# A change to a kernel

A Trainium2 kernel in raw Bass. Each change is traced through the code before it is run; then its result is given, and at the end why.

## The inputs

From the reference program:

~~~python
kernel_name = 'mk_adaln_ffn_d1_seqx_r4_a2b83c'
_drawn_inputs = setup_inputs
def setup_inputs(seed: int=0):
    np.random.seed(seed)
    _w = jnp.asarray
    def _rec_inputs():
        import jax
        import jax.numpy as jnp
        _rk = jax.random.key(seed)
        x = -7.109e-05 + 0.9999 * jax.random.normal(jax.random.fold_in(_rk, 1), (32, 64, 512), jnp.float32)
        _lenS = 64 - jax.random.randint(jax.random.fold_in(_rk, 7), (32,), 0, max(1, 64 // 4) + 1, jnp.int32)
        _lenS2 = 64 - jax.random.randint(jax.random.fold_in(_rk, 8), (32,), 0, max(1, 64 // 4) + 1, jnp.int32)
        itok_B_1_198 = jax.random.randint(jax.random.fold_in(_rk, 11), (32,), 1, 199, jnp.int32)
        return (x, itok_B_1_198)
    x, itok_B_1_198 = _rec_inputs()
    def _L0_cond_setup():
        import jax, jax.numpy as jnp
        import numpy as np
        B, C, T = (128, 64, 512)
        S, D = (200, 64)
        key = jax.random.key(seed)
        k1, k2, k3 = jax.random.split(key, 3)
        x = jax.random.normal(k1, (B, C, T), dtype=jnp.float32)
        conditions = jax.random.randint(k2, (B,), 0, S, dtype=jnp.int64)
        weights = jax.random.normal(k3, (S, C, D), dtype=jnp.float32) / jnp.sqrt(jnp.float32(C))
        return {'x': x, 'conditions': conditions, 'weights': weights}
    _L0_cond_all = _L0_cond_setup()
    _L0_cond_in = {k: v for k, v in _L0_cond_all.items() if k in ('weights',)}
    del _L0_cond_all
    def _L0_ffn_setup():
        import jax, jax.numpy as jnp
        import numpy as np
        E = 8
        CAPACITY_FACTOR = 1.25
        B, T, H, I = (4, 256, 512, 352)
        key = jax.random.key(seed)
        k0, k1, k2, k3, k4 = jax.random.split(key, 5)
        x = jax.random.normal(k0, (B, T, H), jnp.float32)
        Wr = jax.random.normal(k1, (E, H), jnp.float32) * 0.02
        Wg = jax.random.normal(k2, (E, I, H), jnp.float32) * 0.02
        Wu = jax.random.normal(k3, (E, I, H), jnp.float32) * 0.02
        Wd = jax.random.normal(k4, (E, H, I), jnp.float32) * 0.02
        return {'x': x, 'Wr': Wr, 'Wg': Wg, 'Wu': Wu, 'Wd': Wd}
    _L0_ffn_all = _L0_ffn_setup()
    _L0_ffn_in = {k: v for k, v in _L0_ffn_all.items() if k in ('Wr', 'Wg', 'Wu', 'Wd')}
    del _L0_ffn_all
    return {'x': x, 'itok_B_1_198': itok_B_1_198, 'L0_cond_weights': _L0_cond_in['weights'], 'L0_ffn_Wr': _L0_ffn_in['Wr'], 'L0_ffn_Wg': _L0_ffn_in['Wg'], 'L0_ffn_Wu': _L0_ffn_in['Wu'], 'L0_ffn_Wd': _L0_ffn_in['Wd']}
def setup_inputs(seed=0):
    import zlib
    import numpy as np
    out = dict(_drawn_inputs(seed))
    spreads = {}
    factors = {'L0_cond_weights': 4.589,
     'L0_ffn_Wr': 5.386,
     'L0_ffn_Wg': 4.656,
     'L0_ffn_Wu': 4.544,
     'L0_ffn_Wd': 4.542}
    for name, (base, spread) in spreads.items():
        noise = np.random.default_rng([zlib.crc32(name.encode()), seed]).standard_normal(out[name].shape)
        drawn = base * np.exp(spread * noise) if base else spread * noise
        out[name] = jnp.asarray(drawn.astype(out[name].dtype))
    for name, factor in factors.items():
        out[name] = (out[name] * factor).astype(out[name].dtype)
    return out
~~~

## The kernel

This version passes the check below. Parts that the changes do not touch are left out, as marked.

~~~python
from contextlib import ExitStack
import concourse.bass as bass
from concourse import mybir
B, C, D, H = 32, 64, 64, 512
N = B * D
S = 200
E, I = 8, 352
# ... lines 8 to 14 stand in the diff
IP = KI * P
IR = I - (KI - 1) * P
TPE = CAP // P
NT = E * TPE
A = TOP * TT
CQ = P // B
CP = C // CQ
FAR = 100000
UNIT = [(k * 2 * I, (k + 1) * 2 * I) for k in range(KH)] + [(KH * 2 * I, KH * 2 * I + KI * H)]
NU = len(UNIT)
# ... lines 25 to 41 stand in the diff
AHEAD = TPE
# ... lines 43 to 48 stand in the diff
ALU = mybir.AluOpType
# ... lines 50 to 56 stand in the diff
        def sb(name, shape, dt=F32):
# ... lines 58 to 75 stand in the diff
        row_i = sb("row_i", [P, 1], I32)
        part_i = sb("part_i", [P, 1], I32)
# ... lines 78 to 95 stand in the diff
        more = sb("more", [1, E], U16)
        rk = sb("rk", [P, E, A])
        warm = rk[:, :, :].rearrange("p e a -> p (e a)").bitcast(BF16)
        r1 = sb("r1", [P, A])
        over = sb("over", [P, A])
# ... lines 101 to 110 stand in the diff
        src_row = sb("src_row", [P, NT], U32)
        dst_row = sb("dst_row", [P, NT], U32)
        raw = sb("raw", [P, WC])
        whi = sb("whi", [P, 2, WC], F32R)
        wlo = sb("wlo", [P, 2, WC], F32R)
        xhi = sb("xhi", [P, 3, H], F32R)
        xlo = sb("xlo", [P, 3, H], F32R)
        g_sb = sb("g_sb", [P, I])
        h_sb = sb("h_sb", [P, IP])
# ... lines 120 to 139 stand in the diff
        warm_clear = sem("warm_clear")
        cond_in = sem("cond_in")
        wr_in = sem("wr_in")
        x_in = [sem(f"x_in{m}") for m in range(NM)]
# ... lines 144 to 163 stand in the diff
        oh_ok = sem("oh_ok")
        rank_ps = sem("rank_ps")
        more_ok = sem("more_ok")
        slot_ok = sem("slot_ok")
        what_ok = sem("what_ok")
# ... lines 169 to 177 stand in the diff
        raw_in = [sem(f"raw_in{u}") for u in range(NU)]
        whi_ok = sem("whi_ok")
        wlo0_ok = sem("wlo0_ok")
        wlo_ok = sem("wlo_ok")
        xg_in = [sem(f"xg_in{t}") for t in range(TPE)]
# ... lines 183 to 191 left out
        hlo_ok = sem("hlo_ok")
        y_ps = sem("y_ps")
        y_ok = sem("y_ok")
        y_out = [sem(f"y_out{t}") for t in range(TPE)]
        block = ctx.enter_context(nc.Block())
# ... lines 197 to 205 stand in the diff
            return tile(i, s) if isinstance(i, int) else FIRST
        def expert(i, s):
            return i * (PASS // TPE) + s // TPE
        def half_of(s):
            return (s // TPE) % 2
        def gate_up_banks(i, s):
            return bank[3:5] if known(i, s) == 1 else bank[5:7]
        def x_buffer(s):
            return 2 if s % TPE == TPE - 1 else s % TPE % 2
        def passed_over(eng, i, s, full, short):
            more_there = eng.value_load(more[0:1, bass.ds(expert(i, s), 1)])
# ... lines 217 to 236 left out
        def tile_before(eng, i, s, do):
            if s % TPE == 0:
# ... lines 239 to 242 left out
        def _(sp):
            def load_x(m):
                js = slice(m * 2, m * 2 + 2)
                sp.dma_start(x_sb[:, js, :], x_t[:, js, :]).then_inc(x_in[m], 16)
            sp.dma_start(condb[:, :], cond[:, :]).then_inc(cond_in, 16)
            load_x(0)
            load_x(1)
            sp.dma_start(wr_sb[:, :, :], wr[:, :, :]).then_inc(wr_in, 16)
# ... lines 251 to 264 stand in the diff
                    sp.dma_start(raw[:, a:b], wgu[bass.ds(e, 1), u * P:(u + 1) * P, :]
                                 .rearrange("o p i -> (o p) i")).then_inc(raw_in[u], 16)
                else:
                    full = (KI - 1) * P
                    sp.dma_start(raw[:, a:a + (KI - 1) * H].rearrange("p (c h) -> p c h", c=KI - 1),
                                 wd[bass.ds(e, 1), 0:full, :]
# ... lines 271 to 277 stand in the diff
            def init_out(q):
                for m in range(q * XR // 2, (q + 1) * XR // 2):
                    sp.wait_ge(x_in[m], 16)
                sp.dma_start(out_t[:, q * XR:(q + 1) * XR, :],
# ... lines 282 to 288 stand in the diff
                             xf_sb[:, bass.ds(m * 2, 2), :]).then_inc(xf_out, 16)
            for j in range(TT - 2, TT):
                sp.wait_ge(xf_ok, j + 1)
                sp.dma_start(xf_t[:, j:j + 1, :], xf_sb[:, j:j + 1, :]).then_inc(xf_out, 16)
            sp.wait_ge(xg_in[0], 16)
            for u in range(NU):
                sp.wait_ge(wlo0_ok, u + 1)
                load_unit(1, u)
            for t in range(AHEAD):
                sp.wait_ge(xg_in[t], 16)
            for q in range(EARLY_OUT, TT // XR):
                init_out(q)
            sp.dma_start(out[N:N + CAP, :].rearrange("(t p) h -> p t h", p=P),
                         x_sb[:, 0:TPE, :]).then_inc(out_init, 16)
            with sp.Fori(2, E) as e:
                for u in range(NU):
                    sp.wait_ge(wlo_ok, (e - 2) * NU + u + 1)
                    load_unit(e, u)
            for t in range(TPE):
                sp.wait_ge(y_out[t], 16 * E)
        @block.gpsimd
        def _(pool):
            nc.gpsimd.iota(row_i[:, :], [[0, 1]], base=0,
                           channel_multiplier=1).then_inc(consts, 1)
            nc.gpsimd.memset(ident[:, :], 0.0).then_inc(consts, 1)
            pool.wait_ge(consts, 2)
            nc.gpsimd.affine_select(out=ident[:, :], in_=ident[:, :], compare_op=ALU.not_equal,
                                    fill=1.0, base=0, pattern=[[-1, P]],
                                    channel_multiplier=1).then_inc(consts, 1)
            pool.wait_ge(cidx_ok, 1)
            nc.gpsimd.indirect_dma_start(
                out=wsel_sb[:, :], out_offset=None, in_=wcond[:, :],
                in_offset=bass.IndirectOffsetOnAxis(ap=cidx[:, 0:1], axis=0),
            ).then_inc(wsel_in, 16)
            nc.gpsimd.memset(upper[:, :], 1.0).then_inc(consts, 1)
            nc.gpsimd.memset(carry[:, :, :], 1.0).then_inc(consts, 1)
            pool.wait_ge(consts, IDENT + 2)
            nc.gpsimd.affine_select(out=upper[:, :], in_=upper[:, :], compare_op=ALU.is_ge,
                                    fill=0.0, base=0, pattern=[[1, P]],
                                    channel_multiplier=-1).then_inc(consts, 1)
            nc.gpsimd.memset(carry[:, :, 0:1], 0.0).then_inc(consts, 1)
# ... lines 330 to 349 stand in the diff
                if n >= TPE:
                    pool.wait_ge(y_ok, n - TPE + 1)
                nc.gpsimd.indirect_dma_start(
                    out=xg[:, n % TPE, :], out_offset=None, in_=xf_dram[:, :],
                    in_offset=bass.IndirectOffsetOnAxis(ap=src_row[:, n:n + 1], axis=0),
                ).then_inc(xg_in[n % TPE], 16)
            def scatter(n):
                if n % TPE == 0 and n > 0:
                    for q in range(TPE):
                        pool.wait_ge(y_out[q], 16 * (n // TPE))
                pool.wait_ge(y_ok, n + 1)
                nc.gpsimd.indirect_dma_start(
                    out=out[:, :], in_=y_sb[:, n % TPE, :], in_offset=None,
                    out_offset=bass.IndirectOffsetOnAxis(ap=dst_row[:, n:n + 1], axis=0),
                    compute_op=ALU.add,
                ).then_inc(y_out[n % TPE], 16)
# ... lines 366 to 368 left out
            for n in range(NT):
                if n + AHEAD < NT:
                    gather(n + AHEAD)
                if n == HELD:
                    pool.wait_ge(out_init, 16 * (TT // XR + 1))
                if n >= HELD:
                    for scattered in range(0 if n == HELD else n, n + 1):
# ... lines 376 to 406 stand in the diff
                nc.scalar.activation(xhi[:, x_buffer(s), :], ps_xT[:, :],
                                     ACT.Copy).then_inc(xhi_ok, n)
            def next_w_high(i, s):
                if 1 <= known(i, s) <= NT - TPE:
                    w_high((s - 1) % NU, ((s - 1) // NU + 1) % 2, expert(i, s - 1) + 1)
            def y_scale(i, s, n):
                act.wait_ge(y_ps, tile(i, s) + 1)
                if known(i, s) >= TPE:
                    act.wait_ge(y_out[s % TPE], expert(i, s) * 16)
                gates = xg[:, s % TPE, bass.ds(H + expert(i, s), 1)]
                nc.scalar.activation(y_sb[:, s % TPE, :], ps_y[s % 2][:, :], ACT.Copy,
                                     scale=gates).then_inc(y_ok, n)
            def step(i, s, n):
# ... lines 420 to 427 left out
                nc.scalar.activation(hhi[:, x_buffer(s), :], ps_hT[:, 0:IP],
                                     ACT.Copy).then_inc(hhi_ok, n)
                if known(i, s) > 0:
                    tile_before(act, i, s, y_scale)
            act.wait_ge(consts, IDENT)
            nc.scalar.activation(g_sb[:, 0:1], ident[:, 0:1], ACT.Silu).then_inc(silu_warm, 1)
            x_high(0, 0, 1)
            act.wait_ge(silu_warm, 1)
            act.wait_ge(more_ok, 1)
# ... lines 437 to 439 left out
        def _(dve):
            nc.vector.memset(warm[:, :], 0.0).then_inc(warm_clear, 1)
            dve.wait_ge(consts, 1)
            nc.vector.tensor_scalar(part_i[:, :], row_i[:, :], CQ - 1, None,
# ... lines 444 to 448 left out
            nc.vector.tensor_scalar(cidx[:, :], condb[:, :], float(CQ), part[:, :], ALU.mult,
                                    ALU.add).then_inc(cidx_ok, 1)
            nc.vector.memset(ohp[:, :, 0:1], 0.0).then_inc(oh_clear, 1)
            nc.vector.memset(raw[IR:P, DOWN + (KI - 1) * H:WC], 0.0).then_inc(pad_ok, 1)
            chain = [0]
            def link(ins):
# ... lines 455 to 540 stand in the diff
                                    ALU.arith_shift_right)
# ... lines 542 to 566 stand in the diff
                                           ALU.mult)
            dve.wait_ge(lists_ok, 1)
            link(nc.vector.tensor_scalar(odd[:, :], src_row[:, :], 1, C, ALU.logical_shift_right,
                                         ALU.bitwise_and))
# ... lines 571 to 582 stand in the diff
                dve.wait_ge(xhi_ok, tile(i, s) + 1)
                nc.vector.tensor_tensor(xlo[:, b, :], ps_xT[:, :], xhi[:, b, :].bitcast(F32),
                                        ALU.subtract).then_inc(xlo_ok, n)
            def next_w_low(i, s):
                if 1 <= known(i, s) <= NT - TPE:
                    a, b = UNIT[(s - 1) % NU]
                    half = ((s - 1) // NU + 1) % 2
                    dve.wait_ge(whi_ok, tile(i, s) + NU)
                    nc.vector.tensor_tensor(wlo[:, half, a:b], raw[:, a:b],
                                            whi[:, half, a:b].bitcast(F32),
                                            ALU.subtract).then_inc(wlo_ok, 1)
            def step(i, s, n):
# ... lines 595 to 597 left out
                nc.vector.tensor_tensor(h_sb[:, 0:I], g_sb[:, :], gate_up_banks(i, s)[1][:, 0:I],
                                        ALU.mult).then_inc(h_ok, n)
# ... lines 600 to 603 left out
                nc.vector.tensor_tensor(hlo[:, b, :], ps_hT[:, 0:IP], hhi[:, b, :].bitcast(F32),
                                        ALU.subtract).then_inc(hlo_ok, n)
# ... lines 606 to 609 left out
        def _(pe):
            def turned(j):
                if j in TURN_ACT:
                    pe.wait_ge(tT_act_ok, TURN_ACT.index(j) + 1)
                else:
                    pe.wait_ge(tT_dve_ok, TURN_DVE.index(j) + 1)
            def x_tile_turn(j):
                pe.wait_ge(x_in[j // 2], 16)
                if j >= XR:
                    turned(j - XR)
                for k in range(KH):
# ... lines 621 to 659 stand in the diff
                for q in (0, 1):
                    for n in (j, j + 1):
                        rows, cols = quadrants(n)[q]
                        last = nc.tensor.matmul(ps_xf[n % XR][cols, :], wq[rows, n, :],
                                                x_sb[rows, n, :], start=True, stop=True)
# ... lines 665 to 699 stand in the diff
            last.then_inc(rank_ps, 1)
            for j in range(BEFORE_RANKS, TT, 2):
                condition(j)
            pe.wait_ge(what_ok, 1)
# ... lines 704 to 719 stand in the diff
            def x_turn(i, s, n):
                pe.wait_ge(xg_in[s % TPE], (expert(i, s) + 1) * 16)
                if known(i, s) > 0:
                    pe.wait_ge(xlo_ok, tile(i, s) - n + 1)
                for k in range(KH):
                    last = nc.tensor.transpose(ps_xT[:, k * P:(k + 1) * P],
                                               xg[:, s % TPE, k * P:(k + 1) * P], ident[:, :])
                last.then_inc(xT_ps, n)
            def gate_up(i, s, n, ks):
                half, b = half_of(s), x_buffer(s)
                ps_gate, ps_up = gate_up_banks(i, s)
                for left, rights in ((xhi, (whi, wlo)), (xlo, (whi,))):
                    if 0 in ks:
                        pe.wait_ge(xhi_ok if left is xhi else xlo_ok, tile(i, s) + 1)
                    for k in ks:
                        g, u = UNIT[k][0], UNIT[k][0] + I
                        c = slice(k * P, (k + 1) * P)
                        for right in rights:
                            for ps, o in ((ps_gate, g), (ps_up, u)):
                                last = nc.tensor.matmul(
# ... lines 740 to 742 left out
                if KH - 1 in ks:
                    last.then_inc(gu_ps, n)
            def down(i, s, n, cs):
                half, b = half_of(s), x_buffer(s)
                if 0 in cs:
                    pe.wait_ge(hlo_ok, tile(i, s) + 1)
                    if known(i, s) == 0:
                        pe.wait_ge(wlo0_ok, NU)
# ... lines 751 to 754 left out
                for c in cs:
                    o = DOWN + c * H
                    for q, (left, right) in enumerate(((hhi, whi), (hhi, wlo), (hlo, whi))):
                        last = nc.tensor.matmul(ps_y[s % 2][:, :], left[:, b, c * P:(c + 1) * P],
# ... lines 759 to 761 left out
                if KI - 1 in cs:
                    last.then_inc(y_ps, n)
            def turn_h(i, s, n):
                pe.wait_ge(h_ok, tile(i, s) + 1)
                for c in range(KI):
                    last = nc.tensor.transpose(ps_hT[:, c * P:(c + 1) * P],
                                               h_sb[:, c * P:(c + 1) * P], ident[:, :])
                last.then_inc(hT_ps, n)
            def step(i, s, n):
                if known(i, s) == 0:
                    pe.wait_ge(wlo0_ok, KH)
                elif s % TPE == 0:
                    pe.wait_ge(wlo_ok, tile(i, s) - NU + 2)
# ... lines 775 to 792 left out
            pe.wait_ge(more_ok, 1)
            x_turn(0, 0, 1)
            over_slots(pe, step)
            tile_before(pe, PASSES, NT - PASS * PASSES, whole_down)
def kernel(x, itok_B_1_198, L0_cond_weights, L0_ffn_Wr, L0_ffn_Wg, L0_ffn_Wu, L0_ffn_Wd):
    import numpy as np
    import concourse.bacc as bacc
    from concourse.bass_utils import run_bass_kernel_spmd
    arrays = {
# ... lines 802 to 809 stand in the diff
    }
    arrays = {name: np.ascontiguousarray(a) for name, a in arrays.items()}
    nc = bacc.Bacc("TRN2", target_bir_lowering=False, num_devices=1)
    ins = [nc.dram_tensor(name, a.shape, mybir.dt.from_np(a.dtype), kind="ExternalInput").ap()
           for name, a in arrays.items()]
    out = nc.dram_tensor("out", (N + CAP, H), F32, kind="ExternalOutput").ap()
    build(nc, *ins, out)
    r = run_bass_kernel_spmd(nc, [arrays], core_ids=[0])
    return r.results[0]["out"][0:N].reshape(B, C, H)
~~~

## The check

Each version is built for the chip and then run in the instruction-level simulator with its race detector on. The run must end, and the outputs must be finite and agree with the reference within bounds. A version can fail by a data race, a semaphore race, a deadlock, NaN or inf, wrong values, a read of memory that it has not written, or a refusal by the build. The simulator fills memory that was never written with NaN and refuses most reads of bytes that still belong to an earlier tile. The race detector takes semaphore waits and drains, with what follows from them, as order. Queue order serves between TensorE's matmuls and transposes, except in the row-tile case below; on another engine it does not order a compute instruction's write after an earlier compute instruction's read, whatever the distance. It also counts as data races, when nothing orders them, two engines on one PSUM bank and 32-partition quadrant, reads included; two matmuls from different row tiles of one tiling mode into one bank and quadrant; and two Pool instructions in which different Q7 cores both read or both write the same 16 partitions, the cores being counted from each operand's start partition. A wait on an engine's compute instruction covers its earlier compute instructions. Most reads of SBUF or PSUM bytes last written under another tensor's name are refused, padding included.

## Change 1, to the kernel above

~~~diff
--- before.py
+++ after.py
@@ -8,7 +8,6 @@
 TOP = 2
 CAP = int(1.25 * (N * TOP / E))
 P = 128
-Q = 32
 TT = N // P
 KH = H // P
 KI = (I + P - 1) // P
@@ -25,17 +24,16 @@
 DOWN = UNIT[-1][0]
 WC = UNIT[-1][1]
 XR = 4
-GR = 4
-NG = TT // GR
 NM = TT // 2
 HALF = TT // 2
 HG = H + E
 AQ = 8
-BEFORE_RANKS = 8
+BEFORE_RANKS = 4
 EARLY_OUT = 1
 HELD = 3
+W0_EARLY = 2
 WARM_UP = 10
-KEEP_WARM = 18
+KEEP_WARM = 12
 PASS = 2 * TPE
 FIRST = TPE + 1
 PASSES = (NT - FIRST) // PASS
@@ -43,6 +41,7 @@
 F32 = mybir.dt.float32
 F32R = mybir.dt.float32r
 BF16 = mybir.dt.bfloat16
+F16 = mybir.dt.float16
 I32 = mybir.dt.int32
 U32 = mybir.dt.uint32
 U16 = mybir.dt.uint16
@@ -50,7 +49,6 @@
 ACT = mybir.ActivationFunctionType
 AX = mybir.AxisListType.X
 def build(nc, x, cond, wcond, wr, wgu, wd, out):
-    wsel_dram = nc.dram_tensor("wsel_dram", (B, C * D), F32, kind="Internal").ap()
     xf_dram = nc.dram_tensor("xf_dram", (N, HG), F32, kind="Internal").ap()
     ctx = ExitStack()
     with ctx:
@@ -58,18 +56,18 @@
             return ctx.enter_context(nc.sbuf_tensor(name, shape, dt))
         def pb(name):
             return ctx.enter_context(nc.psum_tensor(name, [P, 512], F32))
+        def pb2(name):
+            return ctx.enter_context(nc.psum_tensor(name, [P, 2, 512], F32))
         def sem(name):
             return ctx.enter_context(nc.semaphore(name))
         ident = sb("ident", [P, P])
         upper = sb("upper", [P, P], BF16)
         upper_odd = sb("upper_odd", [P, P], BF16)
-        join = sb("join", [2 * NT, NT])
         ones = sb("ones", [P, P], BF16)
         iota_e = sb("iota_e", [P, E])
-        iota_q = sb("iota_q", [P, P, AQ], BF16)
-        iota_t = sb("iota_t", [P, NT], BF16)
-        tile_of = sb("tile_of", [P, A, NT], BF16)
-        row1 = sb("row1", [P, 1])
+        iota_q = sb("iota_q", [P, P, AQ], F16)
+        iota_t = sb("iota_t", [P, NT, A], F16)
+        number = sb("number", [P, NT, A], F16)
         spare = sb("spare", [P, NT])
         carry = sb("carry", [P, E, A + 1])
         condb = sb("condb", [P, 1], I32)
@@ -78,18 +76,15 @@
         part = sb("part", [P, 1])
         cidx = sb("cidx", [P, 1], U32)
         wq = sb("wq", [P, TT, D])
-        wr_sb = sb("wr_sb", [P, KH, Q])
+        wr_sb = sb("wr_sb", [P, KH, E])
         x_sb = sb("x_sb", [P, TT, H])
-        xrT = sb("xrT", [P, NG, GR * P])
+        turned_sb = sb("turned_sb", [P, XR, KH, P])
         xr = sb("xr", [P, TT, E])
         lg = sb("lg", [P, TT, E])
-        mx = sb("mx", [P, TT])
         ex = sb("ex", [P, TT, E])
         sm = sb("sm", [P, TT])
-        gate = sb("gate", [P, TT, E])
         v8 = sb("v8", [P, TT, 8])
         i8 = sb("i8", [P, TT, 8], U32)
-        choice = sb("choice", [P, TOP, TT])
         ohp = sb("ohp", [P, E, A + 1], BF16)
         oh = ohp[:, :, 1:A + 1]
         run = sb("run", [P, E, A + 1])
@@ -101,10 +96,8 @@
         slot_f = sb("slot_f", [P, A])
         slot = sb("slot", [P, A], I32)
         slot_i = sb("slot_i", [P, 2, A], I32)
-        slot_tp = sb("slot_tp", [P, 2, A], BF16)
-        what = sb("what", [P, A, 2, NT], BF16)
-        pick_t = what[:, :, 0, :]
-        where = sb("where", [2 * NT, P])
+        slot_tp = sb("slot_tp", [P, 2, A], F16)
+        pick_t = sb("pick_t", [P, NT, A], F16)
         odd = sb("odd", [P, NT], U32)
         token = sb("token", [P, NT], U32)
         empty = sb("empty", [P, NT])
@@ -120,20 +113,23 @@
         hhi = sb("hhi", [P, 3, IP], F32R)
         hlo = sb("hlo", [P, 3, IP], F32R)
         tiles = sb("tiles", [P, TT * HG])
-        tT_sb = tiles[:, 0:TT * H].rearrange("p (g k c) -> p g k c", g=NG, k=KH)
         xf_sb = tiles[:, :].rearrange("p (j h) -> p j h", h=HG)
         xg = tiles[:, 0:TPE * HG].rearrange("p (t h) -> p t h", h=HG)
         y_sb = tiles[:, TPE * HG:TPE * (HG + H)].rearrange("p (t h) -> p t h", h=H)
-        wsel_sb = raw[:, 0:CP * D]
-        pick_p = (xrT[:, :, :].rearrange("p g c -> p (g c)").bitcast(BF16)
+        wsel_sb = tiles[:, 0:CP * D]
+        pick_p = (turned_sb[:, :, :, :].rearrange("p r k c -> p (r k c)").bitcast(F16)
                   .rearrange("p (g q a) -> p g q a", q=P, a=AQ))
-        bank = [pb(f"bank{n}") for n in range(8)]
+        low_banks = [pb(f"bank{n}") for n in range(4)]
+        ps_lg = pb2("bank4_5")
+        bank = low_banks + [ps_lg[:, 0, :], ps_lg[:, 1, :]] + [pb("bank6"), pb("bank7")]
         ps_tT = ps_xf = bank[0:XR]
-        ps_xrT, ps_xr, ps_lg = bank[5], bank[6], (bank[4], bank[7])
-        ps_rank, ps_slot, ps_total, ps_join = bank[5], bank[6], bank[7], bank[5]
+        ps_xr = bank[6][:, 0:TT * E]
+        ps_total = bank[6][:, TT * E:TT * E + E * (A + 1)]
+        ps_slot = bank[6][:, 512 - NT:512]
+        ps_rank = bank[7][:, 0:E * A]
         ps_hT, ps_xT, ps_y = bank[7], bank[2], bank[0:2]
         consts = sem("consts")
-        CONSTS = 18
+        CONSTS = 14
         IDENT = 3
         UPPER = 6
         pad_ok = sem("pad_ok")
@@ -144,20 +140,17 @@
         part_ok = sem("part_ok")
         cidx_ok = sem("cidx_ok")
         wsel_in = sem("wsel_in")
-        wsel_out = sem("wsel_out")
         wq_in = sem("wq_in")
         tT_ps = sem("tT_ps")
         tT_act_ok = sem("tT_act_ok")
         tT_dve_ok = sem("tT_dve_ok")
-        xrT_ps = sem("xrT_ps")
-        xrT_ok = sem("xrT_ok")
         xr_ps = sem("xr_ps")
         xr_ok = sem("xr_ok")
         lg_ps = sem("lg_ps")
         sub_ok = sem("sub_ok")
+        gates_ok = sem("gates_ok")
         ex_ok = sem("ex_ok")
         route = sem("route")
-        gate_cols_ok = sem("gate_cols_ok")
         xf_ps = sem("xf_ps")
         xf_ok = sem("xf_ok")
         xf_out = sem("xf_out")
@@ -169,9 +162,6 @@
         pick_ok = sem("pick_ok")
         oh_clear = sem("oh_clear")
         odd_ok = sem("odd_ok")
-        choice_ok = sem("choice_ok")
-        where_ok = sem("where_ok")
-        join_ps = sem("join_ps")
         slot_ps = sem("slot_ps")
         lists_ok = sem("lists_ok")
         out_init = sem("out_init")
@@ -197,9 +187,10 @@
         x_t = x.rearrange("(j p) h -> p j h", p=P)
         xf_t = xf_dram.rearrange("(j p) h -> p j h", p=P)
         out_t = out[0:N, :].rearrange("(j p) h -> p j h", p=P)
-        wsel_t = wsel_dram.rearrange("(j t) (c d) -> (t c) j d", t=2, d=D)
-        TURN_ACT = [j for j in range(TT) if j % 2 == 0 or j == TT - 1]
-        TURN_DVE = [j for j in range(TT) if j not in TURN_ACT]
+        TURN_DVE = [1, 4, 7, 10, 13, 15]
+        TURN_ACT = [j for j in range(TT) if j not in TURN_DVE]
+        def lg_of(j):
+            return ps_lg[:, j % 2, j // 2 * E:(j // 2 + 1) * E]
         def tile(i, s):
             return i * PASS + s
         def known(i, s):
@@ -251,14 +242,18 @@
             sp.wait_ge(x_in[0], 16)
             load_x(2)
             load_x(3)
+            sp.wait_ge(x_in[1], 16)
+            load_x(4)
+            def place(j):
+                sp.dma_start(wq[:, j, :], wsel_sb[j * 2 * CQ:(j + 1) * 2 * CQ, :]
+                             .rearrange("q (c d) -> q c d", d=D)).then_inc(wq_in, 16)
             sp.wait_ge(wsel_in, 16)
-            for j in range(TT):
-                sp.dma_start(wq[:, j, :],
-                             wsel_sb[j * 8:(j + 1) * 8, :].rearrange("q (c d) -> q c d", d=D)).then_inc(wq_in, 16)
-            load_x(4)
-            load_x(5)
-            load_x(6)
-            load_x(7)
+            for m in range(5, NM):
+                for j in range((m - 5) * 4, (m - 4) * 4):
+                    place(j)
+                load_x(m)
+            for j in range(12, TT):
+                place(j)
             def load_unit(e, u):
                 a, b = UNIT[u]
                 if u < KH:
@@ -271,7 +266,6 @@
                                  .rearrange("o (c p) h -> p (o c) h", p=P)).then_inc(raw_in[u], 16)
                     sp.dma_start(raw[0:IR, a + (KI - 1) * H:b], wd[bass.ds(e, 1), full:I, :]
                                  .rearrange("o p h -> (o p) h")).then_inc(raw_in[u], 16)
-            sp.wait_ge(wq_in, 256)
             sp.wait_ge(pad_ok, 1)
             for u in range(NU):
                 load_unit(0, u)
@@ -282,7 +276,7 @@
                              x_sb[:, q * XR:(q + 1) * XR, :]).then_inc(out_init, 16)
             for q in range(EARLY_OUT):
                 init_out(q)
-            sp.wait_ge(gate_cols_ok, 1)
+            sp.wait_ge(gates_ok, 1)
             with sp.Fori(0, TT // 2 - 1) as m:
                 sp.wait_ge(xf_ok, m * 2 + 2)
                 sp.dma_start(xf_t[:, bass.ds(m * 2, 2), :],
@@ -330,20 +324,13 @@
             nc.gpsimd.memset(ones[:, :], 1.0).then_inc(consts, 1)
             nc.gpsimd.memset(h_sb[:, I:IP], 0.0).then_inc(consts, 1)
             for t, pattern, base, step in (
-                    (iota_e[:, :], [[1, E]], 0, 0), (row1[:, :], [[0, 1]], 1, 1),
-                    (tile_of[:, :, :], [[0, TOP], [1, TT], [0, NT]], 0, 0),
-                    (iota_t[:, :], [[1, NT]], 0, 0),
+                    (iota_e[:, :], [[1, E]], 0, 0),
+                    (number[:, :, :], [[0, NT], [0, TOP], [P, TT]], 1, 1),
+                    (iota_t[:, :, :], [[1, NT], [0, A]], 0, 0),
                     (iota_q[:, :, :], [[1, P], [0, AQ]], 0, 0),
                     (spare[:, :], [[0, E], [P, TPE]], N, 1)):
                 nc.gpsimd.iota(t, pattern, base=base, channel_multiplier=step,
                                allow_small_or_imprecise_dtypes=True).then_inc(consts, 1)
-            pool.wait_ge(consts, CONSTS - 3)
-            nc.gpsimd.memset(join[:, :], 0.0).then_inc(consts, 1)
-            for n, (fill, base) in enumerate(((1.0, 0), (float(P), -NT))):
-                pool.wait_ge(consts, CONSTS - 2 + n)
-                nc.gpsimd.affine_select(out=join[:, :], in_=join[:, :], compare_op=ALU.not_equal,
-                                        fill=fill, base=base, pattern=[[-1, NT]],
-                                        channel_multiplier=1).then_inc(consts, 1)
             pool.wait_ge(lists_ok, 1)
             pool.wait_ge(xf_out, 16 * (TT // 2 + 1))
             def gather(n):
@@ -376,31 +363,31 @@
                         scatter(scattered)
         @block.scalar
         def _(act):
-            def exps(h):
-                act.wait_ge(sub_ok, h + 1)
-                js = slice(h * HALF, (h + 1) * HALF)
-                nc.scalar.activation(ex[:, js, :], lg[:, js, :], ACT.Exp).then_inc(ex_ok, 1)
             def xf_copy(n, s):
                 act.wait_ge(xf_ps, n + 1)
                 nc.scalar.activation(xf_sb[:, bass.ds(n, 1), 0:H], ps_xf[s][:, :].unsqueeze(1),
                                      ACT.Copy).then_inc(xf_ok, 1)
             for j in TURN_ACT:
                 act.wait_ge(tT_ps, j + 1)
-                nc.scalar.activation(tT_sb[:, j // GR, :, j % GR * P:(j % GR + 1) * P],
+                if j >= XR:
+                    act.wait_ge(xr_ps, j - XR + 1)
+                nc.scalar.activation(turned_sb[:, j % XR, :, :],
                                      ps_tT[j % XR][:, :].rearrange("p (k c) -> p k c", k=KH),
                                      ACT.Copy).then_inc(tT_act_ok, 1)
-            for h in range(2):
-                exps(h)
+            def w_high(u, half, e):
+                a, b = UNIT[u]
+                act.wait_ge(raw_in[u], (e + 1) * (16 if u < KH else 32))
+                nc.scalar.activation(whi[:, half, a:b], raw[:, a:b], ACT.Copy).then_inc(whi_ok, 1)
+            for u in range(W0_EARLY):
+                w_high(u, 0, 0)
+            act.wait_ge(sub_ok, 1)
+            nc.scalar.activation(ex[:, :, :], lg[:, :, :], ACT.Exp).then_inc(ex_ok, 1)
             for n in range(XR):
                 xf_copy(n, n)
             with act.Fori(1, TT // XR) as i:
                 for s in range(XR):
                     xf_copy(i * XR + s, s)
-            def w_high(u, half, e):
-                a, b = UNIT[u]
-                act.wait_ge(raw_in[u], (e + 1) * (16 if u < KH else 32))
-                nc.scalar.activation(whi[:, half, a:b], raw[:, a:b], ACT.Copy).then_inc(whi_ok, 1)
-            for u in range(NU):
+            for u in range(W0_EARLY, NU):
                 w_high(u, 0, 0)
             def x_high(i, s, n):
                 act.wait_ge(xT_ps, tile(i, s) + 1)
@@ -455,86 +442,84 @@
                 chain[0] += 1
                 ins.then_inc(route, 1)
                 dve.wait_ge(route, chain[0])
-            def gates_first(h):
+            def turn_copy(j):
+                dve.wait_ge(tT_ps, j + 1)
+                if j >= XR:
+                    dve.wait_ge(xr_ps, j - XR + 1)
+                nc.vector.tensor_copy(
+                    turned_sb[:, j % XR, :, :],
+                    ps_tT[j % XR][:, :].rearrange("p (k c) -> p k c", k=KH)).then_inc(tT_dve_ok, 1)
+            def xr_copy(m):
+                dve.wait_ge(xr_ps, m * 2 + 2)
+                nc.vector.tensor_copy(
+                    xr[:, m * 2:m * 2 + 2, :], ps_xr[:, m * 2 * E:(m * 2 + 2) * E]
+                    .rearrange("p (j e) -> p j e", e=E)).then_inc(xr_ok, 1)
+            def top_two(m):
+                dve.wait_ge(lg_ps, m + 1)
+                for j in (m * 2, m * 2 + 1):
+                    last = nc.vector.max(v8[:, j, :], lg_of(j))
+                link(last)
+                for j in (m * 2, m * 2 + 1):
+                    last = nc.vector.max_index(i8[:, j, :], v8[:, j, :], lg_of(j))
+                link(last)
+            top = i8[:, :, 0:TOP].rearrange("p j c -> p c j")
+            def one_hot(h):
                 js = slice(h * HALF, (h + 1) * HALF)
-                wide = [P, HALF, E]
-                dve.wait_ge(lg_ps, (h + 1) * NG)
-                lg_v = ps_lg[h][:, 0:HALF * E].rearrange("p (j e) -> p j e", e=E)
-                link(nc.vector.reduce_max(mx[:, js], lg_v, AX))
-                nc.vector.tensor_tensor(lg[:, js, :], lg_v,
-                                        mx[:, js].unsqueeze(2).broadcast_to(wide),
-                                        ALU.subtract).then_inc(sub_ok, 1)
-            def gates(h):
-                js = slice(h * HALF, (h + 1) * HALF)
-                wide = [P, HALF, E]
-                dve.wait_ge(ex_ok, h + 1)
-                link(nc.vector.reduce_sum(sm[:, js], ex[:, js, :], AX))
-                link(nc.vector.reciprocal(sm[:, js], sm[:, js]))
-                link(nc.vector.tensor_tensor(gate[:, js, :], ex[:, js, :],
-                                             sm[:, js].unsqueeze(2).broadcast_to(wide), ALU.mult))
-                for j in range(h * HALF, (h + 1) * HALF):
-                    last = nc.vector.max(v8[:, j, :], gate[:, j, :])
-                link(last)
-                for j in range(h * HALF, (h + 1) * HALF):
-                    last = nc.vector.max_index(i8[:, j, :], v8[:, j, :], gate[:, j, :])
-                link(last)
-            def xrT_copy(g):
-                dve.wait_ge(xrT_ps, g + 1)
-                nc.vector.tensor_copy(xrT[:, g, :], ps_xrT[:, :]).then_inc(xrT_ok, 1)
-            def xr_sum(g):
-                dve.wait_ge(xr_ps, g + 1)
-                js = slice(g * GR, (g + 1) * GR)
-                parts = ps_xr[:, :].rearrange("p (j k c) -> p j c k", j=GR, k=KH)
-                nc.vector.reduce_sum(xr[:, js, :], parts[:, :, 0:E, :], AX).then_inc(xr_ok, 1)
-            def tT_copy(j):
-                dve.wait_ge(tT_ps, j + 1)
-                nc.vector.tensor_copy(
-                    tT_sb[:, j // GR, :, j % GR * P:(j % GR + 1) * P],
-                    ps_tT[j % XR][:, :].rearrange("p (k c) -> p k c", k=KH)).then_inc(tT_dve_ok, 1)
-            for j in TURN_DVE[0:2]:
-                tT_copy(j)
+                wide = [P, E, TOP, HALF]
+                nc.vector.tensor_tensor(
+                    oh.rearrange("p e (c j) -> p e c j", c=TOP)[:, :, :, js],
+                    iota_e[:, :].unsqueeze(2).unsqueeze(3).broadcast_to(wide),
+                    top[:, :, js].unsqueeze(1).broadcast_to(wide),
+                    ALU.is_equal).then_inc(oh_ok, 1)
             dve.wait_ge(consts, UPPER)
             nc.vector.tensor_copy(upper_odd[:, :], upper[:, :]).then_inc(odd_ok, 1)
             dve.wait_ge(odd_ok, 1)
             nc.vector.memset(upper_odd[0:C, C:P], 0.0).then_inc(odd_ok, 1)
             nc.vector.memset(upper_odd[C:P, 0:C], 1.0).then_inc(odd_ok, 1)
-            for g in range(NG):
-                for j in TURN_DVE[2 * g + 2:2 * g + 3]:
-                    tT_copy(j)
-                xrT_copy(g)
-                for j in TURN_DVE[2 * g + 3:2 * g + 4]:
-                    tT_copy(j)
-                if g == NG - 1:
-                    gates_first(0)
-                xr_sum(g)
-            gates(0)
-            gates_first(1)
-            gates(1)
-            dve.wait_ge(consts, CONSTS)
-            wide = [P, E, TOP, TT]
-            top = i8[:, :, 0:TOP].rearrange("p j c -> p c j")
-            nc.vector.tensor_tensor(oh.rearrange("p e (c j) -> p e c j", c=TOP),
-                                    iota_e[:, :].unsqueeze(2).unsqueeze(3).broadcast_to(wide),
-                                    top.unsqueeze(1).broadcast_to(wide),
-                                    ALU.is_equal).then_inc(oh_ok, 1)
-            nc.vector.tensor_copy(choice[:, :, :], top).then_inc(choice_ok, 1)
-            ch = choice[:, :, :].rearrange("p c j -> p (c j)")
-            nc.vector.tensor_copy(xf_sb[:, :, H:HG], gate[:, :, :]).then_inc(gate_cols_ok, 1)
-            dve.wait_ge(choice_ok, 1)
+            for m in range(NM):
+                for j in TURN_DVE:
+                    if j // 2 == m:
+                        turn_copy(j)
+                if m >= 1:
+                    xr_copy(m - 1)
+                if m >= 3:
+                    top_two(m - 3)
+                if m == NM - 1:
+                    dve.wait_ge(consts, CONSTS)
+                    top_two(m - 2)
+                    one_hot(0)
+            xr_copy(NM - 1)
+            for m in range(NM - 2, NM):
+                top_two(m)
+            wide = [P, TT, E]
+            nc.vector.tensor_tensor(lg[:, :, :].rearrange("p (j o) e -> p j o e", o=2),
+                                    ps_lg[:, :, 0:HALF * E].rearrange("p o (j e) -> p j o e", e=E),
+                                    v8[:, :, 0:1].rearrange("p (j o) e -> p j o e", o=2)
+                                    .broadcast_to([P, HALF, 2, E]),
+                                    ALU.subtract).then_inc(sub_ok, 1)
+            one_hot(1)
+            dve.wait_ge(ex_ok, 1)
+            link(nc.vector.reduce_sum(sm[:, :], ex[:, :, :], AX))
+            link(nc.vector.reciprocal(sm[:, :], sm[:, :]))
+            nc.vector.tensor_tensor(xf_sb[:, :, H:HG], ex[:, :, :],
+                                    sm[:, :].unsqueeze(2).broadcast_to(wide),
+                                    ALU.mult).then_inc(gates_ok, 1)
+            dve.wait_ge(oh_ok, 2)
             dve.wait_ge(rank_ps, 1)
-            within = ps_rank[:, 0:E * A].rearrange("p (e a) -> p e a", e=E)
+            within = ps_rank.rearrange("p (e a) -> p e a", e=E)
             def flat(t):
                 return t[:, :, :].rearrange("p e a -> p (e a)")
             link(nc.vector.tensor_tensor_scan(flat(run), flat(carry),
-                                              ps_total[:, 0:E * (A + 1)], 0.0,
+                                              ps_total, 0.0,
                                               ALU.mult, ALU.add))
             link(nc.vector.tensor_tensor(rk[:, :, :], run[:, :, 0:A], within, ALU.add))
             link(nc.vector.tensor_tensor(rk[:, :, :], rk[:, :, :], oh, ALU.mult))
             link(nc.vector.reduce_sum(r1[:, :], rk[:, :, :].rearrange("p e a -> p a e"), AX))
             nc.vector.tensor_scalar(over[:, :], r1[:, :], float(CAP), float(FAR),
                                     ALU.is_gt, ALU.mult)
-            link(nc.vector.scalar_tensor_tensor(slot_f[:, :], ch, float(CAP), r1[:, :],
-                                                ALU.mult, ALU.add))
+            link(nc.vector.scalar_tensor_tensor(
+                slot_f[:, :].rearrange("p (c j) -> p c j", c=TOP), top, float(CAP),
+                r1[:, :].rearrange("p (c j) -> p c j", c=TOP), ALU.mult, ALU.add))
             link(nc.vector.scalar_tensor_tensor(slot[:, :], over[:, :], -1.0, slot_f[:, :],
                                                 ALU.add, ALU.add))
             nc.vector.tensor_scalar(slot_i[:, 0, :], slot[:, :], P.bit_length() - 1, None,
@@ -542,25 +527,29 @@
             link(nc.vector.tensor_scalar(slot_i[:, 1, :], slot[:, :], P - 1, None, ALU.bitwise_and))
             nc.vector.tensor_copy(slot_tp[:, :, :], slot_i[:, :, :]).then_inc(slot_ok, 1)
             dve.wait_ge(slot_ok, 1)
-            nc.vector.tensor_scalar(more[:, :].unsqueeze(2), run[0:1, :, A:A + 1],
-                                    -float((TPE - 1) * P), 0.0,
-                                    ALU.add, ALU.max).then_inc(more_ok, 1)
-            wide = [P, A, NT]
-            link(nc.vector.tensor_tensor(pick_t, iota_t[:, :].unsqueeze(1).broadcast_to(wide),
-                                         slot_tp[:, 0, :].unsqueeze(2).broadcast_to(wide),
+            wide = [P, NT, A]
+            link(nc.vector.tensor_tensor(pick_t[:, :, :], iota_t[:, :, :],
+                                         slot_tp[:, 0, :].unsqueeze(1).broadcast_to(wide),
                                          ALU.is_equal))
-            link(nc.vector.tensor_tensor(what[:, :, 1, :], pick_t, tile_of[:, :, :], ALU.mult))
-            nc.vector.tensor_scalar(pick_t, pick_t, row1[:, :], None,
+            nc.vector.tensor_tensor(pick_t[:, :, :], pick_t[:, :, :], number[:, :, :],
                                     ALU.mult).then_inc(what_ok, 1)
             for q in range(A // AQ):
                 nc.vector.tensor_tensor(
                     pick_p[:, q, :, :], iota_q[:, :, :],
                     slot_tp[:, 1, q * AQ:(q + 1) * AQ].unsqueeze(1).broadcast_to([P, P, AQ]),
                     ALU.is_equal).then_inc(pick_ok, 1)
+            nc.vector.tensor_scalar(more[:, :].unsqueeze(2), run[0:1, :, A:A + 1],
+                                    -float((TPE - 1) * P), 0.0,
+                                    ALU.add, ALU.max).then_inc(more_ok, 1)
+            def w0_low(u):
+                a, b = UNIT[u]
+                dve.wait_ge(whi_ok, u + 1)
+                nc.vector.tensor_tensor(wlo[:, 0, a:b], raw[:, a:b], whi[:, 0, a:b].bitcast(F32),
+                                        ALU.subtract).then_inc(wlo0_ok, 1)
+            for u in range(W0_EARLY):
+                w0_low(u)
             dve.wait_ge(slot_ps, 1)
-            nc.vector.tensor_copy(where[:, :], ps_slot[0:2 * NT, 0:P]).then_inc(where_ok, 1)
-            dve.wait_ge(join_ps, 1)
-            got = ps_join[:, 0:NT]
+            got = ps_slot
             nc.vector.tensor_scalar(src_row[:, :], got, -1.0, 0.0, ALU.add,
                                     ALU.max).then_inc(lists_ok, 1)
             nc.vector.scalar_tensor_tensor(empty[:, :], got, 0.0, spare[:, :], ALU.is_equal,
@@ -571,12 +560,7 @@
             link(nc.vector.tensor_tensor(token[:, :], src_row[:, :], odd[:, :], ALU.bitwise_xor))
             nc.vector.tensor_tensor(dst_row[:, :], token[:, :], empty[:, :],
                                     ALU.add).then_inc(lists_ok, 1)
-            def w0_low(u):
-                a, b = UNIT[u]
-                dve.wait_ge(whi_ok, u + 1)
-                nc.vector.tensor_tensor(wlo[:, 0, a:b], raw[:, a:b], whi[:, 0, a:b].bitcast(F32),
-                                        ALU.subtract).then_inc(wlo0_ok, 1)
-            for u in range(KH):
+            for u in range(W0_EARLY, KH):
                 w0_low(u)
             def x_low(i, s, n):
                 b = x_buffer(s)
@@ -621,39 +605,23 @@
                     last = nc.tensor.transpose(ps_tT[j % XR][:, k * P:(k + 1) * P],
                                                x_sb[:, j, k * P:(k + 1) * P], ident[:, :])
                 last.then_inc(tT_ps, 1)
-            def router(g):
-                for j in range(g * GR, (g + 1) * GR):
-                    turned(j)
-                if g >= 1:
-                    pe.wait_ge(xrT_ok, g)
+            def router(j):
+                turned(j)
                 for k in range(KH):
-                    last = nc.tensor.matmul(ps_xrT[k * Q:(k + 1) * Q, :], wr_sb[:, k, :],
-                                            tT_sb[:, g, k, :], start=True, stop=True)
-                last.then_inc(xrT_ps, 1)
-            def turn(g):
-                pe.wait_ge(xrT_ok, g + 1)
-                if g >= 1:
-                    pe.wait_ge(xr_ok, g)
-                for j in range(GR):
-                    last = nc.tensor.transpose(ps_xr[:, j * P:(j + 1) * P],
-                                               xrT[:, g, j * P:(j + 1) * P], ident[:, :])
+                    last = nc.tensor.matmul(ps_xr[:, j * E:(j + 1) * E], turned_sb[:, j % XR, k, :],
+                                            wr_sb[:, k, :], start=(k == 0), stop=(k == KH - 1))
                 last.then_inc(xr_ps, 1)
             def quadrants(j):
                 low, high = slice(0, C), slice(C, P)
                 return ((low, low), (high, high)) if j % 2 == 0 else ((low, high), (high, low))
-            def logits(g):
-                pe.wait_ge(xr_ok, g + 1)
-                pe.wait_ge(wq_in, 256)
-                for odd in range(2):
-                    if 2 * g + odd > 0:
-                        pe.wait_ge(lg_ps, 2 * g + odd)
-                    for j in range(g * GR + odd, (g + 1) * GR, 2):
-                        c = j % HALF * E
-                        for rows, cols in quadrants(j):
-                            last = nc.tensor.matmul(ps_lg[j // HALF][cols, c:c + E],
-                                                    wq[rows, j, :], xr[rows, j, :],
-                                                    start=True, stop=True)
-                    last.then_inc(lg_ps, 1)
+            def logits(m):
+                pe.wait_ge(xr_ok, m + 1)
+                pe.wait_ge(wq_in, 16 * (m * 2 + 2))
+                for j in (m * 2, m * 2 + 1):
+                    for rows, cols in quadrants(j):
+                        last = nc.tensor.matmul(lg_of(j)[cols, :], wq[rows, j, :], xr[rows, j, :],
+                                                start=True, stop=True)
+                last.then_inc(lg_ps, 1)
             def condition(j):
                 if j >= XR:
                     pe.wait_ge(xf_ok, j - XR + 2)
@@ -665,35 +633,32 @@
                 last.then_inc(xf_ps, 2)
             pe.wait_ge(warm_clear, 1)
             for _ in range(WARM_UP):
-                nc.tensor.matmul(ps_lg[0][:, :], warm[:, 0:P], warm[:, :], start=True, stop=True)
+                nc.tensor.matmul(bank[4], warm[:, 0:P], warm[:, :], start=True, stop=True)
             pe.wait_ge(consts, IDENT)
-            for j in range(GR):
-                x_tile_turn(j)
-            pe.wait_ge(wr_in, 16)
-            for g in range(NG):
-                if g < NG - 1:
-                    x_tile_turn((g + 1) * GR)
-                    x_tile_turn((g + 1) * GR + 1)
-                else:
-                    logits(0)
-                router(g)
-                if g < NG - 1:
-                    x_tile_turn((g + 1) * GR + 2)
-                    x_tile_turn((g + 1) * GR + 3)
-                else:
-                    logits(1)
-                turn(g)
-            for g in range(2, NG):
-                logits(g)
+            for m in range(NM):
+                x_tile_turn(m * 2)
+                x_tile_turn(m * 2 + 1)
+                if m == 1:
+                    pe.wait_ge(wr_in, 16)
+                if m >= 1:
+                    router(m * 2 - 2)
+                    router(m * 2 - 1)
+                if m >= 3:
+                    logits(m - 3)
+            logits(NM - 3)
+            router(TT - 2)
+            router(TT - 1)
+            for m in range(NM - 2, NM):
+                logits(m)
             for j in range(0, BEFORE_RANKS, 2):
                 condition(j)
             pe.wait_ge(consts, CONSTS)
-            pe.wait_ge(oh_ok, 1)
+            pe.wait_ge(oh_ok, 2)
             pe.wait_ge(oh_clear, 1)
             o = ohp[:, :, :].rearrange("p e a -> p (e a)")
-            nc.tensor.matmul(ps_total[:, 0:E * (A + 1)], ones[:, :], o, start=True, stop=True)
+            nc.tensor.matmul(ps_total, ones[:, :], o, start=True, stop=True)
             pe.wait_ge(odd_ok, 3)
-            within = ps_rank[:, 0:E * A].rearrange("p (e a) -> p e a", e=E)
+            within = ps_rank.rearrange("p (e a) -> p e a", e=E)
             for o_j, left in enumerate((upper, upper_odd)):
                 last = nc.tensor.matmul(within[:, :, o_j::2], left[:, :], oh[:, :, o_j::2],
                                         start=True, stop=True)
@@ -704,16 +669,12 @@
             for a in range(A):
                 if a % AQ == 0:
                     pe.wait_ge(pick_ok, a // AQ + 1)
-                last = nc.tensor.matmul(ps_slot[0:2 * NT, 0:P],
-                                        what[:, a, :, :].rearrange("p w t -> p (w t)"),
-                                        pick_p[:, a // AQ, :, a % AQ],
+                last = nc.tensor.matmul(ps_slot, pick_p[:, a // AQ, :, a % AQ], pick_t[:, :, a],
                                         start=(a == 0), stop=(a == A - 1))
             last.then_inc(slot_ps, 1)
-            pe.wait_ge(where_ok, 1)
-            nc.tensor.matmul(ps_join[:, 0:NT], where[:, :], join[:, :], start=True,
-                             stop=True).then_inc(join_ps, 1)
             for _ in range(KEEP_WARM):
-                nc.tensor.matmul(ps_hT[:, :], ones[:, :],
+                nc.tensor.matmul(ps_hT[:, :], iota_q[:, 0:P // AQ, :]
+                                 .rearrange("p q a -> p (q a)"),
                                  iota_q[:, 0:H // AQ, :].rearrange("p q a -> p (q a)"),
                                  start=True, stop=True)
             pe.wait_ge(xf_ok, TT)
@@ -802,8 +763,7 @@
         "x": np.asarray(x).reshape(B * C, H),
         "cond": np.repeat(np.asarray(itok_B_1_198).reshape(B, 1), CQ, axis=0),
         "wcond": np.asarray(L0_cond_weights).reshape(S * CQ, CP * D),
-        "wr": np.pad(np.asarray(L0_ffn_Wr).T.reshape(KH, P, E).transpose(1, 0, 2),
-                     ((0, 0), (0, 0), (0, Q - E))),
+        "wr": np.asarray(L0_ffn_Wr).T.reshape(KH, P, E).transpose(1, 0, 2),
         "wgu": np.concatenate([np.asarray(w).transpose(0, 2, 1) for w in (L0_ffn_Wg, L0_ffn_Wu)],
                               axis=2),
         "wd": np.asarray(L0_ffn_Wd).transpose(0, 2, 1),
~~~

### Trace

1. The diff, hunk by hunk.
 - Constants: Q, GR and NG go; BEFORE_RANKS 4, W0_EARLY 2, KEEP_WARM 12, F16 is added.
 - Tensors: `join`, `tile_of`, `row1`, `what`, `where`, `xrT`, `gate`, `choice` and `mx` go; `turned_sb`, `number` and `pick_t` come; `iota_q`, `iota_t` and `slot_tp` become F16. `wsel_sb` moves from `raw` to `tiles`, `pick_p` onto `turned_sb`.
 - PSUM: banks 4 and 5 become one tensor `ps_lg`; `ps_xr`, `ps_total` and `ps_slot` share bank 6; `ps_rank` is in bank 7.
 - Semaphores: CONSTS 14; `xrT_*`, `choice_ok`, `where_ok`, `join_ps` and `gate_cols_ok` go; `gates_ok` comes.
 - SP: `place(j)` is interleaved with `load_x`; the wait for `wq_in` at 256 goes.
 - Pool: three iotas change and the join block goes.
 - ACT: guarded turn copies, early `w_high`, one Exp.
 - DVE: per-pair `xr_copy` and `top_two`, a new gate path, the fp16 pick.
 - PE: `router(j)` writes bank 6 directly, `logits(m)` per pair, the slot matmul is transposed.
 - Host: `wr` loses its padding.

2. Constants by hand: CAP = 640, TT = 16, KH = 4, NM = 8, TPE = 5, NT = 40, A = 32, CQ = 4, CP = 16. Pool increments of `consts`: three for row and ident, four for upper and carry, one each for `ones` and `h_sb`, making 9; five iotas make 14 = CONSTS. UPPER = 6 is still the upper select.

3. Is fp16 exact for `number`? Its largest value is 1 + 127 + 128·15 = 2048, exact in fp16. A dropped slot gives (100000 + at most about 7000) >> 7, below 850, also exact. Each slot collects at most one nonzero product, so `ps_slot` holds row + 1, and `got - 1` is the row as before. The pattern 40·2·16 fills [NT, A]. This closes.

4. Aliases. `pick_p` needs 4·128·8 = 4096 fp16 elements; `turned_sb` has 2048 fp32 per partition, the same bytes. Its DVE writes follow `rank_ps`, which PE posts after every router, so the readers are finished. `wsel_sb` covers `tiles[:, 0:1024]`. The gate columns and `xf_copy` write there after all logits, whose last wait is `wq_in` ≥ 256. With sixteen DMAs that wait is complete.

5. `turned_sb` slot reuse: ACT and DVE wait `xr_ps, j - XR + 1`, meaning router(j-4) has finished reading slot j%4. PE turns tile j only after `turned(j - XR)`, so `ps_tT` is guarded as well.

6. Can the loops deadlock? PE trip m needs turn copies up to 2m-1, which DVE makes by its trip m-1. DVE trip m waits for routers to 2m-1 and logits(m-3), both on PE trip m. On trip 7, `top_two(5)` needs logits(5), which PE issues right after its loop with `xr_ok` ≥ 6, met on DVE trip 6. SP's x and `wq` loads depend only on `x_in` and `wsel_in`. No cycle is visible.

7. Bank 6 during routing. PE writes `ps_xr[:, j * E:(j + 1) * E]` and DVE reads in `xr_copy(m)` after `dve.wait_ge(xr_ps, m * 2 + 2)`. Is the following router held until that read ends? The old block had `pe.wait_ge(xr_ok, g)` before reusing its bank; `router(j)` now has only `turned(j)`.
 - PE trip 1: turns 2 and 3, routers 0 and 1; `xr_ps` reaches 2. DVE trip 1 starts `xr_copy(0)`, reading columns 0:16 of bank 6 on all partitions.
 - PE trip 2: turn 4 waits `turned(0)` on ACT; turn 5 waits `turned(1)`, a DVE copy issued before `xr_copy(0)`. Router(2) waits `turned(2)`, and 2 is in TURN_ACT. That ACT copy waits only for `tT_ps` ≥ 3. Router(3) is also ACT's.
 - The first PE wait that covers `xr_copy(0)` is for tile 4, whose DVE copy comes on DVE trip 2. `turned(4)` is first asked for on PE trip 3, at router(4). `logits(0)` waits `xr_ok` ≥ 1 only on trip 3 too.
 So router(2) and router(3) write bank 6 with nothing ordering them after the DVE read of bank 6. The columns differ, 16:32 against 0:16, but the Trainium skill's PSUM page puts the conflict at bank × 32-partition quadrant, disjoint columns included. The check counts it as a data race. The missing edge is structural and does not depend on timing.

8. A middle trip: `xr_copy(3)` is on DVE trip 4, for routers 6 and 7. Router(8) and router(9) on PE trip 5 wait ACT copies 8 and 9. Turn 10 waits `turned(6)` and turn 11 waits `turned(7)`, the latter from DVE trip 3. `logits(1)` on PE trip 4 waits only `xr_ok` ≥ 2. Again nothing covers `xr_copy(3)`, so the fault repeats.

9. Banks 4 and 5. `top_two(0)` reads both on DVE trip 3, after `lg_ps` ≥ 1 and after `xr_copy(2)`. `logits(1)` on PE trip 4 writes both after `xr_ok` ≥ 2, which means only `xr_copy(1)`. The DVE copy of tile 7 also precedes `top_two(0)`, so router(7) gives no order. This is a second bank conflict, later than step 7's. Within each of the two banks, the row tiles of one logits pair do go to different quadrants, so PE against PE is clean there.

10. `wq_in`. `pe.wait_ge(wq_in, 16 * (m * 2 + 2))` asks for 32 at m = 0, while all sixteen `place` DMAs add to the same semaphore and SP issues several without waiting for earlier ones. The Trainium skill's DMA page says completion is not FIFO and that two in-flight DMAs sharing a semaphore can meet a wait between them. Place(2) and place(3) can help fill the 32 before place(0) has landed. That is a semaphore race, first waited on at PE trip 3. The former single wait for 256 had no such weakness.

11. Later banks. `ps_total` occupies columns 128:392 and `ps_slot` 472:512 of bank 6. PE writes the slots after `what_ok`, which follows the DVE scan. `ps_rank` in bank 7 is read before `slot_ok`, so the KEEP_WARM matmuls into bank 7 come later. Both are ordered.

12. Legality. `max` sees 8 elements, and the subtract has one PSUM tensor and v8 in SBUF. `bank[4]` as a view slices as its users need. Nothing printed suggests a refusal.

13. Ranking. Router(2) against `xr_copy(0)` in bank 6 is met first, on PE trip 2, and is unordered on every schedule. The bank 4 and 5 conflict and the shared `wq_in` come from trip 3 on. The forecast is a data race through a PSUM bank conflict, with the `wq_in` semaphore race as the runner-up should the detector report that one first.

Verdict before the run: it fails with a data race (chance of passing: 6 in 100).

### Result

The version failed with a data race.

~~~text
PsumBankConflict: PSUM bank conflict (core 0): DVE READ(bank6) and the earlier PE WRITE(bank6) both use PSUM bank 6, partitions 0-31, and nothing orders them: the earlier instruction is PE instruction #48 and engine DVE is only synchronized with PE instructions through #34.
Prior Instruction I-1653 :  PE Matmult out=[dt.float32@bank6_set+24:[[512, 128], [1, 8]]] in=[dt.float32@wr_sb_set+8:[[32, 128], [1, 8]], dt.float32@turned_sb_set+1664:[[2048, 128], [1, 128]]] start_tensor_calc=False stop_tensor_calc=False tile_size=(128, 128) tile_position=(0, 0) 
Current Instruction I-1175 : DVE TensorCopy wait:S[xr_ps]>=2 out=[dt.float32@xr_set:[[128, 128], [1, 16]]] in=[dt.float32@bank6_set:[[512, 128], [1, 16]]]  update:S[xr_ok]++1
~~~

## Trying a fix

Step 7 found it: offset 24 is tile 3's columns, so PE #48 is a `router(3)` matmul, while DVE's `TensorCopy` is `xr_copy(0)`, synchronized only through #34. Router pairs must wait for `xr_ok`; steps 9 and 10 name the further missing orders, mended here too.

~~~diff
--- before.py
+++ after.py
@@ -141,5 +141,5 @@
         cidx_ok = sem("cidx_ok")
         wsel_in = sem("wsel_in")
-        wq_in = sem("wq_in")
+        wq_in = [sem(f"wq_in{m}") for m in range(NM)]
         tT_ps = sem("tT_ps")
         tT_act_ok = sem("tT_act_ok")
@@ -247,5 +247,5 @@
             def place(j):
                 sp.dma_start(wq[:, j, :], wsel_sb[j * 2 * CQ:(j + 1) * 2 * CQ, :]
-                             .rearrange("q (c d) -> q c d", d=D)).then_inc(wq_in, 16)
+                             .rearrange("q (c d) -> q c d", d=D)).then_inc(wq_in[j // 2], 16)
             sp.wait_ge(wsel_in, 16)
             for m in range(5, NM):
@@ -607,4 +607,6 @@
                 last.then_inc(tT_ps, 1)
             def router(j):
+                if j >= 2:
+                    pe.wait_ge(xr_ok, j // 2)
                 turned(j)
                 for k in range(KH):
@@ -617,5 +619,7 @@
             def logits(m):
                 pe.wait_ge(xr_ok, m + 1)
-                pe.wait_ge(wq_in, 16 * (m * 2 + 2))
+                pe.wait_ge(wq_in[m], 32)
+                if m >= 1:
+                    pe.wait_ge(route, 2 * m)
                 for j in (m * 2, m * 2 + 1):
                     for rows, cols in quadrants(j):
~~~

Each router pair now follows the previous `xr_copy`; `logits(m)` follows both links of `top_two(m - 1)`, where `route` stands at 2m. Each `wq_in[m]` counts only its own two DMAs, all 32 of them. Every new wait rests on PE work issued earlier, so no cycle appears. Seven more semaphores seem affordable. The main risk is a later fault in the rewritten gate or slot path, hidden so far. Chance of passing: 80 in 100.

The patched version passed the check.

The patched version passed in the simulator and was not run on a chip. The wait in `router` cures the reported fault, giving up overlap between a router pair and the previous pair's copy. The `route` and `wq_in[m]` edits mend steps 9 and 10, but no run tested them alone. "Every new wait rests on PE work issued earlier" is false of `wq_in[m]`, which rests on SP's DMAs.

## Why change 1 failed

The Trainium skill's PSUM page and the check set the same rule: two engines on one bank and 32-partition quadrant need an order, even for disjoint columns. Before the change, `turn(g)` waited for `xr_ok` before rewriting bank 6, and each half's logits had a bank of their own.

A chip would be exposed as well: that page reports error 1004 and wrong data for colliding readers. This pair was not run there.

The trace in hindsight. Step 7 decided it, with the bank, the engines and the router and copy that the message bears out. The failing run settles step 7 only.

The repeat in step 8, the bank 4 and 5 conflict in step 9 and the shared `wq_in` in step 10 were not run to a report. The patched version orders all of them, so its pass does not show which of them the check would have reported. Step 12's legality reading fits the fact that the version was built and simulated.

To carry over. When results are packed into separate columns of one PSUM bank, check that each later matmul into a 32-partition quadrant of that bank is ordered, directly or through other waits, after the other engine's earlier access to that quadrant, because disjoint columns do not prevent the conflict.
